# A change to a kernel

A Trainium2 kernel in Tile. Each change is traced through the code before it is run; then its result is given, and at the end why.

## The inputs

From the reference program:

~~~python
kernel_name = 'mk_xattn_seq_d1_seqx_r2_2a8985'
def setup_inputs(seed: int=0):
    np.random.seed(seed)
    _w = jnp.asarray
    def _rec_inputs():
        import jax
        import jax.numpy as jnp
        _rk = jax.random.key(seed)
        x = -0.000125 + 0.9999 * jax.random.normal(jax.random.fold_in(_rk, 1), (8, 1024, 1024), jnp.float32)
        _lenS = 1024 - jax.random.randint(jax.random.fold_in(_rk, 7), (8,), 0, max(1, 1024 // 4) + 1, jnp.int32)
        _lenS2 = 64 - jax.random.randint(jax.random.fold_in(_rk, 8), (8,), 0, max(1, 64 // 4) + 1, jnp.int32)
        _ctx_1024P = jax.random.normal(jax.random.fold_in(_rk, 11), (8, 16, 512), jnp.float32)
        _ctx_1024c = jax.random.dirichlet(jax.random.fold_in(_rk, 511), 0.3 * jnp.ones((16,), jnp.float32), (8, 64))
        _ctx_1024t = jnp.einsum('bsk,bkd->bsd', _ctx_1024c, _ctx_1024P)
        _ctx_1024t = _ctx_1024t * jax.lax.rsqrt(jnp.mean(jnp.square(_ctx_1024t)) + 1e-12) * 0.953939
        ctx_1024 = 4.13588e-05 + 0.999923 * (_ctx_1024t + 0.3 * jax.random.normal(jax.random.fold_in(_rk, 611), (8, 64, 512), jnp.float32))
        return (x, ctx_1024)
    x, ctx_1024 = _rec_inputs()
    def _L0_xattn_setup():
        import jax, jax.numpy as jnp
        import numpy as np
        EPS = 1e-06
        def _rmsnorm(x, w):
            var = jnp.mean(jnp.square(x), axis=-1, keepdims=True)
            return x * jax.lax.rsqrt(var + EPS) * w
        key = jax.random.key(seed)
        ks = jax.random.split(key, 6)
        B, N, M = (4, 2048, 1024)
        d_model, memory_dim = (1024, 512)
        hidden_states = jax.random.normal(ks[0], (B, N, d_model), dtype=jnp.float32)
        memory = jax.random.normal(ks[1], (B, M, memory_dim), dtype=jnp.float32)
        W_mem = jax.random.normal(ks[2], (d_model, memory_dim), dtype=jnp.float32) / np.sqrt(memory_dim)
        W_gate = jax.random.normal(ks[3], (d_model, 2 * d_model), dtype=jnp.float32) / np.sqrt(2 * d_model)
        b_gate = jax.random.normal(ks[4], (d_model,), dtype=jnp.float32) * 0.01
        norm_w = jnp.ones((d_model,), dtype=jnp.float32)
        return {'hidden_states': hidden_states, 'memory': memory, 'W_mem': W_mem, 'W_gate': W_gate, 'b_gate': b_gate, 'norm_w': norm_w}
    _L0_xattn_all = _L0_xattn_setup()
    _L0_xattn_in = {k: v for k, v in _L0_xattn_all.items() if k in ('W_mem', 'W_gate', 'b_gate', 'norm_w')}
    del _L0_xattn_all
    return {'x': x, 'ctx_1024': ctx_1024, 'L0_xattn_W_mem': _L0_xattn_in['W_mem'], 'L0_xattn_W_gate': _L0_xattn_in['W_gate'], 'L0_xattn_b_gate': _L0_xattn_in['b_gate'], 'L0_xattn_norm_w': _L0_xattn_in['norm_w']}
~~~

## The kernel

This version passes the check below. Parts that the changes do not touch are left out, as marked.

~~~python
from contextlib import ExitStack
import concourse.bass as bass
import concourse.tile as tile
from concourse import mybir
from concourse.masks import make_identity
from concourse._compat import with_exitstack
F32 = mybir.dt.float32
AF = mybir.ActivationFunctionType
ALU = mybir.AluOpType
AX = mybir.AxisListType
PSUM = bass.MemoryType.PSUM
DRAM = bass.MemoryType.DRAM
P = 128
# ... lines 14 to 25 left out
):
    nc = tc.nc
    B, N, D = x.shape
    M, E = mem.shape[1:]
    QT = 4 * P
    QPB = N // QT
    NQ = B * QPB
# ... lines 33 to 35 left out
    H = 512
    C = 256
    NPAIR = BM // P
    SCALE = 1.0 / float(D) ** 0.5
    Q4 = D // 4
    B32 = 32
# ... lines 42 to 47 left out
    apool = ctx.enter_context(tc.tile_pool(name="apool", bufs=1))
    rot = ctx.enter_context(tc.tile_pool(name="rot", bufs=2))
    small = ctx.enter_context(tc.tile_pool(name="small", bufs=1))
    ps = ctx.enter_context(tc.tile_pool(name="ps", bufs=1, space=PSUM))
    ps_ctx = ctx.enter_context(tc.tile_pool(name="ps_ctx", bufs=2, space=PSUM))
    dram = ctx.enter_context(tc.tile_pool(name="dram", bufs=1, space=DRAM))
    pin = tc.keep_in_program_order
    def mm(o, lhsT, rhs, start, stop):
        pin(nc.tensor.matmul(o, lhsT, rhs, start=start, stop=stop, skip_group_check=True))
    def tt(eng, o, a, b, op):
        pin(eng.tensor_tensor(o, a, b, op))
    def load(o, i):
        pin(nc.sync.dma_start(o, i))
    def t4k(pool, shape, tag, name):
        return pool.tile(shape, F32, tag=tag, name=name)
# ... lines 63 to 66 left out
    def bank(tag, shape, name):
        return ps.tile(shape, F32, tag=tag, name=name)
# ... lines 69 to 71 left out
    for _ in range(4):
# ... lines 73 to 96 left out
    def load_xq(q):
        b, n0 = q // QPB, (q % QPB) * QT
# ... lines 99 to 102 left out
    R11, R21, R12, R22, T4, T1, T2 = range(7)
    def cut(t):
        names = "abc"[: len(t.shape) - 2]
        return t.rearrange(f"p {' '.join(names)} (g j) -> p {' '.join(names)} g j", j=J)
# ... lines 107 to 150 left out
    pt += [ps_ctx.tile([P, BM], F32, tag="ctx", name=f"pt{k}") for k in (1, 2)]
# ... lines 152 to 155 left out
        pin(nc.scalar.activation(w_main(o, k), w_main(b, k), AF.Copy, scale=-1.0))
    def outer_add(o, h, c):
        rows = rows_by_chunk(w_gate_t[:D, :], KD)[:, 4 * h : 4 * h + 4, c * H : (c + 1) * H]
        pin(nc.gpsimd.dma_start(w_main(o), rows, accum_op=ALU.add))
# ... lines 160 to 166 left out
    KH = KD // 2
# ... lines 168 to 173 left out
    both = [ps_ctx.tile([P, H], F32, tag="ctx", name=f"pm_ctx{t}") for t in range(2)]
# ... lines 175 to 178 left out
    def pm_product(pgs, l, r, start=False, k_first=False):
        if not isinstance(l, tuple):
            l = l[:, 0], l[:, 1]
        order = [(j, k) for j in range(KH) for k in range(2)]
# ... lines 183 to 288 left out
    s1 = t4k(apool, [P, KH, HM], "s1", "mp_s1")
    s2 = t4k(apool, [P, KH, HM], "s2", "mp_s2")
    s3 = t4k(small, [P, KH, HM], "nw", "mp_s3")
    for i in range(2):
        tt(nc.vector, mp_half(s1, i), mp_half(m22, i), by_rows(both[i]), ALU.add)
    for i in range(2):
        tt(nc.vector, mp_half(s3, i), mp_half(m11, i), by_rows(both[i]), ALU.subtract)
    for i in range(2):
        tt(nc.vector, mp_half(s2, i), mp_half(s1, i), m11_banks[i], ALU.subtract)
# ... lines 298 to 303 left out
    sTs, attnTs, scs, mxs, dens, mps, mgs = {}, {}, {}, {}, {}, {}, {}
    def where(q, t=0):
        return q // QPB, (q % QPB) * QT + t * P
    def transpose_x(q, t, half):
        key = q, t // 2, half
        if key not in A:
            A[key] = t4k(
                apool, [P, KH, 2 * P], f"a{t // 2 + 1}{half + 1}", f"a{t // 2 + 1}{half + 1}_{q}"
# ... lines 312 to 319 left out
    def outer_s(q, n):
        a11, a12, a21, a22 = (A.get((q, r, h)) for r in range(2) for h in range(2))
        if n == 3:
            S[q, 3] = a21
            tt(nc.vector, a21, a11, a21, ALU.subtract)
            return
        s = S[q, n] = t4k(apool, [P, KH, 2 * P], f"s{n}", f"s{n}_{q}")
        if n == 1:
            tt(nc.vector, s, a21, a22, ALU.add)
        elif n == 2:
            tt(nc.vector, s, S[q, 1], a11, ALU.subtract)
        else:
            tt(nc.vector, s, a12, S[q, 2], ALU.subtract)
    def left(q, o):
# ... lines 334 to 344 left out
    def inner_s(q, o, part):
        l11, l12, l21, l22 = quarters(left(q, o))
        if part == 0:
            L2[q, o] = t4k(rot, [P, 4, 2, P], "l2", f"l2_{q}_{o}")
        s1, s2, s3, s4 = (L2[q, o][:, i, :, :] for i in range(4))
        sums = (
            (s3, l11, l21, ALU.subtract),
            (s1, l21, l22, ALU.add),
# ... lines 353 to 359 stand in the diff
        tags = ("c", "ed1")
        pst = [bank(t, [P, 2 * P], f"psT{q}_{t}") for t in tags]
        mpb = mps[q // QPB]
        for k in range(KD):
            for g in range(2):
                rows = slice(g * P // 2, (g + 1) * P // 2)
                for r in range(2):
                    mm(
                        pst[g][r * M : (r + 1) * M, :],
# ... lines 369 to 372 left out
                    )
        sT = t4k(apool, [P, 2, P], "s4", f"sT{q}")
        pin(nc.scalar.copy(sT.rearrange("p t c -> p (t c)"), pst[0]))
        sTs[q] = sT, pst[1]
    def add_scores(q):
        sT, part = sTs[q]
        flat = sT.rearrange("p t c -> p (t c)")
        tt(nc.vector, flat, flat, part, ALU.add)
        sTs[q] = sT
    def turn_scores(q):
        sT = sTs.pop(q)
        sc = scs[q] = t4k(small, [P, 2 * P // B32, B32], "x", f"sc{q}")
        pin(nc.vector.transpose(sc.rearrange("p n m -> p (n m)"), sT.rearrange("p t c -> p (t c)")))
        mx = mxs[q] = t4k(small, [P, 2, 8], "mx", f"mx{q}")
        pin(nc.vector.tensor_reduce(mx[:, 0], sc, AX.X, ALU.max))
    def other_half(o, i, scale):
        for g in range(4):
            pin(
                nc.scalar.activation(
                    o[g * B32 : (g + 1) * B32],
                    i[(g ^ 1) * B32 : ((g ^ 1) + 1) * B32],
                    AF.Copy,
                    scale=scale,
                )
            )
    def table(func):
        t = t4k(small, [P, 1], "warm", "warm")
        pin(nc.scalar.activation(t, eps_sb, func))
# ... lines 401 to 412 stand in the diff
                    sc[:, n],
                    AF.Exp,
                    bias=mx[:, 0, n : n + 1],
                    scale=SCALE,
# ... lines 417 to 430 stand in the diff
        at = attnTs[q] = t4k(apool, [P, 8, P], "a11", f"attnT{q}")
        pin(
            nc.vector.transpose(
                at[:, 0:2].rearrange("p t c -> p (t c)"), sc.rearrange("p n m -> p (n m)")
            )
        )
        for g in (1, 0):
            pin(
                nc.scalar.copy(
# ... lines 440 to 451 stand in the diff
        else:
            mps[b] = shared()[1][:, 4 * P :].rearrange("p (k m) -> p k m", m=M)
        load(mps[b], mpd[:, :, b * M : (b + 1) * M])
    def load_mg(b):
        mgs[b] = t4k(small, [P, D], "mg", f"mg{b}")
        for g in range(2):
            load(mgs[b][g * M : (g + 1) * M, :], mgd[g, b * M : (b + 1) * M, :])
    steady = []
    def shared():
        if not steady:
            steady.extend(t4k(rot, [P, D], "u", f"steady{i}") for i in range(2))
        return steady
    def ext(o):
        return outer_b[o][:, :, H:]
    def ext_outer(o, b, eng):
        def part(h, c):
            return mps[b][:, KH * h : KH * (h + 1), B32 * c : B32 * (c + 1)]
        e = ext(o)
        if o in (1, 2, 3):
            pin(nc.scalar.copy(e, part(o != 1, o == 3)))
        elif o == 4:
            tt(eng, e, part(1, 0), part(1, 1), ALU.subtract)
            tt(eng, e, e, part(0, 1), ALU.add)
            tt(eng, e, e, part(0, 0), ALU.subtract)
        else:
            tt(eng, e, part(o != 5, 1), part(0, o != 5), ALU.subtract)
            if o == 6:
                tt(eng, e, e, part(0, 0), ALU.add)
    def ext_inner(o, eng):
# ... lines 481 to 483 left out
        t4, t1, t2 = (inner_t[o][:, i, :, C:] for i in range(3))
        for e, a, b in ((t1, r12, r11), (t2, r22, t1), (t4, r21, t2), (r12, r22, r12)):
            tt(eng, e, a, b, ALU.subtract)
# ... lines 487 to 499 left out
    def rows(b):
        return t4k(apool, [P, 2, Q4], "s2", f"rows{b}")
    def store_rows(b, t):
        for i in range(4):
            load(
                mgd[0, b * M : (b + 1) * M, i * Q4 : (i + 1) * Q4].rearrange(
# ... lines 506 to 509 left out
    def first_rows():
        t = spare[:, 0, :, :]
        for h in range(2):
            pin(
                nc.vector.transpose(
                    chunks(t, KD)[:, h * KH : (h + 1) * KH], mpT[0][h][:, :, 0:M]
# ... lines 516 to 528 left out
    def second_left(l, t, pre=None):
        l11, l12, l21, l22 = quarters(l)
        p11, p12, _, p22 = (l11, l12, l21, l22) if pre is None else pre
# ... lines 532 to 540 left out
    def preload_left(l, pgs):
        l11, l12, l21, l22 = quarters(l)
        halves = [pg.rearrange("p (h k c) -> p h k c", k=2, c=P)[:, h] for pg in pgs for h in range(2)]
        p22, p11, p12 = (preload(pg, a) for pg, a in zip(halves, (l22, l11, l12)))
        return p11, p12, None, p22
    def second_product(left, right, pgs, zs, hooks):
        l11, l12, l22, s1, s2, s3, s4 = left
# ... lines 548 to 551 left out
        def product(o, l, r, start=False):
            for k in range(2):
                mm(o, l[:, k, :], r[k] if isinstance(r, list) else r[:, k, :], start and k == 0, k == 1)
# ... lines 555 to 686 left out
    for part in range(2):
# ... lines 688 to 696 left out
    lt3 = const.tile([P, 6, C], F32, tag="it2", name="mg_left3")
# ... lines 698 to 701 left out
    w6_banks = [preload(pg, w_main(6, k)) for k, pg in enumerate((*up, both[0]))]
# ... lines 703 to 707 left out
    for k, pg in enumerate(w6_banks):
        tt(nc.vector, w_main(4, k), w_main(2, k), pg, ALU.subtract)
    for o, n in ((6, 0), (6, 1), (6, 2), (6, 3), (4, 0)):
        inner_sum(nc.gpsimd, o, n)
    def last_w4():
        tt(nc.vector, w_main(4, 3), w_main(2, 3), both[1], ALU.subtract)
# ... lines 714 to 717 left out
    def a21_sum():
        S[0, 1] = t4k(apool, [P, KH, 2 * P], "s1", "s1_0")
# ... lines 720 to 737 left out
    due, beside = {}, {}
    def at(slot, fn, *args):
        due.setdefault(slot, []).append(lambda: fn(*args))
    def mid(key, fn, *args):
        beside.setdefault(key, []).append(lambda: fn(*args))
    ORDER = (1, 6, 7, 5, 4, 2, 3)
    SLOTS = 49
    def plan(q):
        t0 = SLOTS * q
        nxt = q + 1 < NQ
        if q == 0:
            for t, fn, *args in FIRST:
                at(t, fn, *args)
        if not nxt:
            at(t0, transpose_x, q, 0, 1)
            at(t0 + 1, transpose_x, q, 1, 1)
            at(t0 + 8, outer_s, q, 3)
            at(t0 + 18, outer_s, q, 4)
        for i, o in enumerate(ORDER):
            for part, t in enumerate(INNER):
                if i + 1 < len(ORDER):
                    at(t0 + 7 * i + t, inner_s, q, ORDER[i + 1], part)
# ... lines 760 to 768 stand in the diff
            at(t0 + 24, add_bias, mgd[1, M:, :])
        if not nxt:
            for t, fn, *args in LAST:
                at(t0 + t, fn, *args)
            return
        for t, fn, *args in NEXT_X if q + 2 < NQ else NEXT_X[:8]:
            at(t0 + t, fn, q + 1, *args)
        if q + 2 < NQ:
            at(t0 + LOAD_X, load_xq, q + 2)
        if q % QPB == 0 and q:
            at(t0 + 30, load_mg, q // QPB)
        if (q + 2) % QPB == 0 and q + 2 < NQ:
            at(t0 + LOAD_MP, load_mp, (q + 2) // QPB)
        if (q + 1) % QPB == 0:
            b = (q + 1) // QPB
            at(t0 + TURN_MP, turn_mp, b)
            at(t0 + TURN_MP + 1, store_mp, b)
# ... lines 786 to 792 stand in the diff
    LOAD_MP = 43
    TURN_MP = 14
    for o in (2, 3):
        w1_place(o)
    slot = 0
    def step():
        nonlocal slot
        for fn in due.pop(slot, ()):
            fn()
    def load_nw():
        nonlocal nw_sb
        nw_sb = t4k(small, [P, D], "nw", "nw_sb")
# ... lines 805 to 809 left out
    def rows_of(a, q, t):
        b, n0 = where(q, t)
        return a[b, n0 : n0 + P, :].rearrange("p (h c) -> p h c", c=H)
    def gated(q, t, h, pc):
        g = half_of(q, t, h)
        tt(nc.vector, g, g, pc, ALU.mult)
    def sigmoid(q, t, h):
        g = half_of(q, t, h)
        pin(nc.scalar.activation(g, g, AF.Sigmoid))
    def residual(q, t):
        pin(nc.gpsimd.dma_start(main(q, t), rows_of(x, q, t), accum_op=ALU.add))
    rst = {}
    def square(q, t):
        if t % 2 == 0:
            rst[q, t // 2] = t4k(rot, [P, 2], "ss", f"ss{q}_{t // 2}")
        ss = rst[q, t // 2]
        junk = t4k(apool, [P, 2, H], "s2", f"junk{q}_{t}")
# ... lines 827 to 831 left out
    def root(q, row):
        ss = rst[q, row]
        pin(nc.scalar.activation(ss, ss, AF.Sqrt, bias=eps_sb, scale=1.0 / D))
        pin(nc.vector.reciprocal(ss, ss))
    def norm(q, t, h):
# ... lines 837 to 839 left out
        if 2 * t + h in BY_SCALAR:
            scaled = ps_ctx.tile([P, H], F32, tag="ctx", name=f"scaled{q}_{t}_{h}")
            pin(nc.scalar.activation(scaled, g, AF.Copy, scale=r))
            tt(nc.vector, g, scaled, w, ALU.mult)
        else:
            pin(nc.vector.scalar_tensor_tensor(g, g, r, w, ALU.mult, ALU.mult))
# ... lines 846 to 850 left out
    def sm_max(q):
        mx = mxs[q] = t4k(small, [P, 3, 4], "mx4", f"mx4_{q}")
        two = mx[:, 1:, :].rearrange("p n t -> p (n t)").rearrange("p (t n) -> p t n", n=2)
        for t in range(4):
            pin(nc.vector.tensor_reduce(two[:, t], score_of(q, t), AX.X, ALU.max))
        pin(nc.vector.tensor_reduce(mx[:, 0], two, AX.X, ALU.max))
        pin(nc.vector.tensor_scalar(mx[:, 0], mx[:, 0], -SCALE, None, ALU.mult))
        table(AF.Exp)
    def sm_exp(q, t):
        mx = mxs[q]
        if t == 0:
            dens[q] = t4k(small, [P, 4], "den4", f"den4_{q}")
        pin(
            nc.scalar.activation(
                score_of(q, t),
                score_of(q, t),
                AF.Exp,
                bias=mx[:, 0, t : t + 1],
                scale=SCALE,
                accum_out=dens[q][:, t : t + 1],
            )
        )
    def sm_turn(q, t):
        if t == 0:
            scs[q] = t4k(small, [P, 4, 2, B32], "x", f"xt{q}")
            pin(nc.vector.reciprocal(dens[q], dens[q]))
        s = score_of(q, t)
        pin(nc.scalar.activation(s, s, AF.Copy, scale=dens[q][:, t : t + 1]))
        pin(nc.vector.transpose(scs[q][:, t], s))
    def sm_place(q, g):
        if g == 0:
            attnTs[q] = shared()[1][:, : 4 * P].rearrange("p (t c) -> p t c", c=P)
        for n in range(2):
            pin(
                nc.scalar.copy(
                    attnTs[q][B32 * n : B32 * (n + 1), :, B32 * g : B32 * (g + 1)],
                    scs[q][B32 * g : B32 * (g + 1), :, n, :],
                )
            )
    def sm_double(q, g):
        at_ = attnTs[q]
        pin(nc.scalar.copy(at_[M:P, 2 * g : 2 * g + 2, :], at_[0:M, 2 - 2 * g : 4 - 2 * g, :]))
    xl, halves = {}, {}
    def load_last():
        b, n0 = where(NQ - 1)
        tl = t4k(xqpool, [P, 4, D], "xq", "xl")
        load(tl, x[b, n0 : n0 + QT, :].rearrange("(t p) d -> p t d", p=P))
        for t in range(4):
            xl[t] = tl[:, t, :]
    def half(t, h):
        return half_of(NQ - 1, t, h)
# ... lines 902 to 914 stand in the diff
            halves[t] = t4k(small, [P, 3], f"halves{t}", f"halves{t}"), h
        ss, _ = halves[t]
        junk = t4k(apool, [P, H], "s2", f"junk_{t}_{h}")
        pin(nc.scalar.activation(junk, half(t, h), AF.Square, accum_out=ss[:, h : h + 1]))
        if first:
            pin(
                nc.scalar.activation(
                    ss[:, 2:3], ss[:, h : h + 1], AF.Identity, bias=eps_sb, scale=1.0 / D
                )
            )
    def last_root(t):
        ss, first = halves[t]
        h = 1 - first
# ... lines 928 to 932 left out
    def last_inverse(t):
        rstd = halves[t][0][:, 2:3]
        pin(nc.vector.reciprocal(rstd, rstd))
    def last_weigh(t, h):
        g = half(t, h)
        tt(nc.gpsimd, g, g, nw_sb[:, h * H : (h + 1) * H], ALU.mult)
    def last_norm(eng, t, h, weighed=False):
        b, n0 = where(NQ - 1, t)
        rstd = halves[t][0][:, 2:3]
        cols = slice(h * H, (h + 1) * H)
        g = half(t, h)
        if eng is nc.scalar:
            pin(nc.scalar.activation(g, g, AF.Copy, scale=rstd))
        elif weighed:
            pin(nc.vector.tensor_scalar(g, g, rstd, None, ALU.mult))
        else:
            pin(
                nc.vector.scalar_tensor_tensor(g, g, rstd, nw_sb[:, cols], ALU.mult, ALU.mult)
            )
        load(out[b, n0 : n0 + P, cols], g)
    def blocks(q, row, r, h):
        t = 2 * row + r
        if (q, t) not in O:
            O[q, t] = t4k(gpool, [P, 2, HX], "gate", f"gate{q}_{t}")
        o = O[q, t][:, h, : H if q + 1 == NQ else HX]
        return o.rearrange("p (g n j) -> p n g j", n=2, j=J)
    SUMS = {
        1: [((0, 0), None)],
        6: [((0, 1), (0, 0))],
        7: [((1, 0), (0, 1))],
        5: [((1, 1), (1, 0)), ((0, 1), (0, 1))],
        4: [((1, 0), (1, 0))],
# ... lines 965 to 994 stand in the diff
        for dst, src in SUMS[o]:
            if src is None:
                continue
            if u3 is not None:
                d, a = blocks(q, dst[0], 1, dst[1]), blocks(q, src[0], 1, src[1])
                tt(nc.gpsimd, d, a, both_n(u3), ALU.add)
            if u4 is not None:
                d, a = blocks(q, dst[0], 0, dst[1]), blocks(q, src[0], 0, src[1])
                tt(nc.gpsimd, d[:, 1], a[:, 1], cut(u4), ALU.add)
    def fin_ed(q, o, ed, u3, n=None):
        for dst, src in SUMS[o][n] if n is not None else SUMS[o]:
            d = blocks(q, dst[0], 1, dst[1])
            tt(nc.vector, d, both_n(u3) if src is None else d, cut(ed), ALU.add)
    def fin_af(q, o, af, u4, n=None):
        af = cut(af)
        for dst, src in SUMS[o][n] if n is not None else SUMS[o]:
            d = blocks(q, dst[0], 0, dst[1])
            if src is None:
                pin(nc.scalar.copy(d[:, 0], af[:, 0]))
                tt(nc.vector, d[:, 1], cut(u4), af[:, 1], ALU.add)
            elif src == dst:
                tt(nc.vector, d, d, af, ALU.add)
# ... lines 1017 to 1028 stand in the diff
        step()
        product(ed[:, 0], l22, T4, False)
        step()
        product(ed[:, 1], s1, T1, False)
        tt(nc.vector, u4, u2, ed[:, 1], ALU.add)
        pre(q, o, None, u4)
        last_weigh(1, 0)
        tt(nc.vector, d, d, cut(ed), ALU.add)
        sigmoid(q, 1, 1)
        step()
        product(apart, s4, R22, False)
        tt(nc.vector, a[:, 1], a[:, 1], cut(apart), ALU.add)
        pin(nc.scalar.activation(a[:, 1], a[:, 1], AF.Sigmoid))
        step()
        product(af[:, 0], l12, R21, False)
        tt(nc.vector, a[:, 0], a[:, 0], cut(af)[:, 0], ALU.add)
        pin(nc.scalar.activation(a[:, 0], a[:, 0], AF.Sigmoid))
        table(AF.Sqrt)
        for t in (1, 0):
            gated(q, t, 1, pcs[t])
            last_add(nc.vector, t, 1)
        for t in (1, 0):
            last_square(t, 1)
            last_root(t)
            last_inverse(t)
            last_norm(nc.vector, t, 1)
            if t:
                last_norm(nc.vector, t, 0, True)
            else:
                last_norm(nc.scalar, t, 0)
    BLOCKS = [(t, h) for t in range(4) for h in range(2)]
    seeds = {}
    def seed(q, n, eng=None, tag="ctx"):
        t, h = BLOCKS[n]
# ... lines 1063 to 1075 stand in the diff
            for k in TOKENS:
                mm(g[k, :], at_[M:P, t ^ 2, k], mg[M:P, cols], False, True)
            pin(nc.scalar.activation(half_of(q, t, h), g, AF.Sigmoid))
# ... lines 1079 to 1084 stand in the diff
        return C if q + 1 == NQ else CX
    def wide_post(q, o, u3, u4):
        n = columns(q)
        for dst, _ in SUMS[o]:
            if u3 is not None:
                d = blocks(q, dst[0], 1, dst[1])
                u = cut(u3[:, :n]).unsqueeze(1).to_broadcast([P, 2, n // J, J])
                tt(nc.gpsimd, d, d, u, ALU.add)
            if u4 is not None:
                d = blocks(q, dst[0], 0, dst[1])[:, 1]
                tt(nc.gpsimd, d, d, cut(u4), ALU.add)
    def wide_fin(q, o, ps_, r, n):
        ps_ = cut(ps_[:, : columns(q)])
        for dst, src in SUMS[o]:
            d = blocks(q, dst[0], r, dst[1])[:, n]
            if src is None:
                pin(nc.scalar.copy(d, ps_))
            else:
# ... lines 1103 to 1109 stand in the diff
        l11, l12, l21, l22 = quarters(left(q, o))
        s1, s2, s3, s4 = (L2[q, o][:, i, :, :] for i in range(4))
        us = [shared()[0][:, CX * i : CX * (i + 1)] for i in range(3)]
        first = q == 0 and o == ORDER[0]
        n = columns(q)
        def whole(s):
            if s == T2:
                return inner_t[o][:, T2 - T4].rearrange("p k c -> p (k c)")[:, :H]
            rows = w1[0][:, 0].rearrange("p c x -> p (c x)")[:, : 2 * H]
            return rows.rearrange("p (g n j) -> p n g j", n=2, j=J)[:, 1]
        def product(out, lhsT, s, start, full=False):
            nonlocal slot
            step()
            for k in range(2):
                if full and k == 0:
                    w = whole(s)
                    mm(out if s == T2 else cut(out), lhsT[:, k, :], w, start, False)
                else:
                    w = w_op(o, s, n == CX)[:, k]
                    mm(cut(out[:, :n]), lhsT[:, k, :], w, start and k == 0, k == 1)
            slot += 1
        def one(tag):
            return bank(tag, [P, H], f"{tag}_{q}_{o}")
        def copy(dst, src):
            pin(nc.scalar.copy(dst[:, :n], src[:, :n]))
        if q and o == 5:
            phase(q)
        af0 = one("c" if first else "af0")
        product(af0, l11, R11, True)
        if first:
            copy(us[0], af0)
            ed1, kb, kc, ed0, af1 = (one(t) for t in ("ed1", "b", "af1", "ed0", "af0"))
        else:
            kb = one("b")
            copy(kb, af0)
        if not first:
            kc = one("c")
        product(kc, s3, R12, True, first)
        if not first:
            u3 = us[turns[0] % 3]
            turns[0] += 1
            copy(u3, kc)
        product(kb, s2, T2, first, first)
        if first:
            tt(nc.vector, us[0], us[0], kb[:, :CX], ALU.add)
            u3 = us[1]
            tt(nc.vector, u3, us[0], kc[:, :CX], ALU.add)
        else:
            ed1 = one("ed1")
            copy(ed1, kb)
            ed0 = one("ed0")
            copy(ed0, kb)
        product(af0, l12, R21, False)
        wide_fin(q, o, af0, 0, 0)
        product(ed1, s1, T1, first)
        if first:
            u4 = us[2]
            tt(nc.vector, u4, us[0], ed1[:, :CX], ALU.add)
        else:
            u4 = None
            af1 = one("af1")
            copy(af1, ed1)
        wide_fin(q, o, ed1, 1, 1)
        product(ed0, l22, T4, first)
        wide_fin(q, o, ed0, 1, 0)
        wide_post(q, o, u3, None)
        product(af1, s4, R22, first)
        wide_fin(q, o, af1, 0, 1)
        if first:
            wide_post(q, o, None, u4)
# ... lines 1180 to 1194 left out
        (23, inner_sum, nc.vector, 2, 3),
        (23, inner_sum, nc.vector, 3, 1),
        (29, ext_update, 2, 0, nc.vector),
        (30, inner_sum, nc.vector, 3, 3),
        (34, inner_sum, nc.gpsimd, 3, 2),
        (39, ext_update, 3, 0, nc.vector),
    )
    LAST = (
# ... lines 1203 to 1215 stand in the diff
        (16, 6, nc.vector),
        (35, 7, nc.gpsimd),
        (54, 5, nc.gpsimd),
        (67, 4, nc.gpsimd),
        (68, 2, nc.gpsimd),
        (88, 3, nc.gpsimd),
    )
    VISITS = (
        (1, sm_max),
        (4, sm_exp, 0),
        (5, sm_exp, 1),
        (6, sm_exp, 2),
        (6, sm_exp, 3),
        (8, sm_turn, 0),
        (9, sm_turn, 1),
        (10, sm_turn, 2),
        (10, sm_turn, 3),
        (12, seed, 0),
        (12, sm_place, 0),
        (12, sm_place, 1),
        (13, sm_place, 2),
        (15, sm_place, 3),
        (15, sm_double, 0),
        (20, sm_double, 1),
        (20, seed, 1),
        (21, residual, 0),
        (22, residual, 1),
        (24, residual, 3),
        (26, residual, 2),
        (26, square, 0),
        (31, square, 1),
        (35, root, 0),
        (39, norm, 1, 0),
        (39, square, 2),
        (40, norm, 0, 0),
        (40, square, 3),
        (41, norm, 0, 1),
        (41, root, 1),
        (43, norm, 1, 1),
        (52, norm, 2, 0),
        (52, norm, 2, 1),
# ... lines 1257 to 1262 stand in the diff
        (31, transpose_x, 1, 0),
        (34, transpose_x, 3, 0),
        (35, transpose_x, 2, 1),
        (35, transpose_x, 3, 1),
        (38, outer_s, 1),
        (41, outer_s, 2),
        (46, transpose_x, 0, 1),
        (48, transpose_x, 1, 1),
        (50, outer_s, 3),
        (60, outer_s, 4),
    )
    PCS = "af0", "c", "ed0", "ed1"
    PRE = "ctx", "ctx", "b", "af1"
    def outer_product(q, o):
# ... lines 1277 to 1294 stand in the diff
        pin(nc.scalar.copy(p1, af[:, 0]))
        step()
        kb = bank("b", [P, C], f"kB{q}_{o}")
        product(kb, s2, T2, True)
        tt(nc.vector, u2, p1, kb, ALU.add)
        step()
        kc = bank("c", [P, C], f"kC{q}_{o}")
# ... lines 1302 to 1421 stand in the diff
        step()
def kernel(x, ctx_1024, L0_xattn_W_mem, L0_xattn_W_gate, L0_xattn_b_gate, L0_xattn_norm_w):
    import numpy as np
    import concourse.bacc as bacc
    from concourse.bass_utils import run_bass_kernel_spmd
    nc = bacc.Bacc("TRN2", target_bir_lowering=False, num_devices=1)
    arrays = {
        "in_x": np.ascontiguousarray(x),
# ... lines 1430 to 1435 left out
    args = [
        nc.dram_tensor(n, a.shape, mybir.dt.from_np(a.dtype), kind="ExternalInput").ap()
        for n, a in arrays.items()
    ]
    args.append(nc.dram_tensor("out_0", tuple(np.shape(x)), F32, kind="ExternalOutput").ap())
    with tile.TileContext(nc) as tc:
        tile_gated_cross_attention_rmsnorm(tc, *args)
    r = run_bass_kernel_spmd(nc, [arrays], core_ids=[0])
    return r.results[0]["out_0"]
~~~

## The check

Each version is built for the chip and then run in the instruction-level simulator with its race detector on. The run must end, and the outputs must be finite and agree with the reference within bounds. A version can fail by a data race, a semaphore race, a deadlock, NaN or inf, wrong values, a read of memory that it has not written, or a refusal by the build. The simulator fills memory that was never written with NaN and refuses most reads of bytes that still belong to an earlier tile. Tile gives a tile its slot at its first write; tiles of one tag take their slots in the order in which the code first writes them, while other ready work may be reordered; a deadlock over slots is found when the kernel is built.

## Change 1, to the kernel above

~~~diff
--- before.py
+++ after.py
@@ -353,7 +353,7 @@
             (s2, s1, l11, ALU.subtract),
             (s4, l12, s2, ALU.subtract),
         )
-        order = (1, 2, 0, 3) if q + 1 == NQ and o in ORDER[3:] else (0, 1, 2, 3)
+        order = (1, 2, 0, 3) if q + 1 == NQ and o in ORDER[5:] else (0, 1, 2, 3)
         for i in order[2 * part : 2 * part + 2]:
             tt(nc.gpsimd, *sums[i])
     def scores(q):
@@ -401,12 +401,13 @@
     def softmax_max(q):
         mx = mxs[q]
         other_half(mx[:, 1], mx[:, 0], -SCALE)
-        table(AF.Exp)
-    def softmax_exp(q):
-        sc, mx = scs[q], mxs.pop(q)
-        den = dens[q] = t4k(small, [P, 2, 8], "den", f"den{q}")
-        pin(nc.vector.scalar_tensor_tensor(mx[:, 0], mx[:, 0], -SCALE, mx[:, 1], ALU.mult, ALU.min))
-        for n in range(8):
+    def softmax_exp(q, n0):
+        sc, mx = scs[q], mxs[q]
+        if n0 == 0:
+            dens[q] = t4k(small, [P, 2, 8], "den", f"den{q}")
+            pin(nc.vector.scalar_tensor_tensor(mx[:, 0], mx[:, 0], -SCALE, mx[:, 1], ALU.mult, ALU.min))
+        den = dens[q]
+        for n in range(n0, n0 + 2):
             pin(
                 nc.scalar.activation(
                     sc[:, n],
@@ -417,14 +418,16 @@
                     accum_out=den[:, 0, n : n + 1],
                 )
             )
+    def softmax_half(q):
+        den = dens[q]
         other_half(den[:, 1], den[:, 0], 1.0)
     def softmax_sum(q):
         den = dens[q]
         tt(nc.vector, den[:, 0], den[:, 0], den[:, 1], ALU.add)
         pin(nc.vector.reciprocal(den[:, 0], den[:, 0]))
-    def softmax_scale(q):
-        sc, den = scs[q], dens.pop(q)
-        for n in range(8):
+    def softmax_scale(q, n0):
+        sc, den = scs[q], dens[q]
+        for n in range(n0, n0 + 2):
             pin(nc.scalar.activation(sc[:, n], sc[:, n], AF.Copy, scale=den[:, 0, n : n + 1]))
     def turn_attn(q):
         sc = scs.pop(q)
@@ -440,12 +443,11 @@
                     at[g * M : (g + 1) * M, 2:4, :], at[(1 - g) * M : (2 - g) * M, 0:2, :]
                 )
             )
-    def upper(left):
-        return left ^ 2 if left < 4 else left
+    def upper(t):
+        return t ^ 2
     def attn_difference(q):
         at = attnTs[q]
-        tt(nc.gpsimd, at[M:P, 4:6, :], at[M:P, 2:4, :], at[M:P, 0:2, :], ALU.subtract)
-        tt(nc.gpsimd, at[M:P, 6:8, :], at[M:P, 0:5:4, :], at[M:P, 1:6:4, :], ALU.subtract)
+        tt(nc.gpsimd, at[M:P, 4, :], at[M:P, 2, :], at[M:P, 3, :], ALU.subtract)
     def load_mp(b):
         if b == 0:
             mps[b] = t4k(small, [P, KD, M], "nw", f"mpb{b}")
@@ -760,9 +762,9 @@
                 elif nxt:
                     at(t0 + 7 * i + t, inner_s, q + 1, ORDER[0], part)
         if q:
-            for t, fn, *args in VISITS:
-                at(t0 + (t if nxt else min(t, LATEST)), fn, q - 1, *args)
-            at(t0 + SIGMOID, table, AF.Sigmoid)
+            for t, fn, *args in VISITS if nxt else FINAL:
+                at(t0 + t, fn, q - 1, *args)
+            at(t0 + (SIGMOID if nxt else SIGMOID_LAST), table, AF.Sigmoid)
         if q == 0:
             at(t0 + 40, load_nw)
             at(t0 + 18, add_bias, mgs[0][M:P, :])
@@ -786,7 +788,7 @@
             if b * QPB + 1 < NQ:
                 for t, o, eng in SCORES_IN:
                     at(t0 + t, ext_update, o, b, eng)
-    LATEST = 46
+    SIGMOID_LAST = 18
     LOAD_X = 51
     INNER = 1, 1
     SIGMOID = 18
@@ -902,13 +904,6 @@
     def last_add(eng, t, h, cols=slice(0, H)):
         g = half(t, h)[:, cols]
         tt(eng, g, g, xl[t][:, h * H : (h + 1) * H][:, cols], ALU.add)
-    def last_gated(t, h, pc):
-        gated(NQ - 1, t, h, pc)
-        last_add(nc.vector, t, h)
-        if t > 1 and t in halves:
-            at(slot + (2 if t == 3 else 1), last_square, t, h)
-        else:
-            last_square(t, h)
     def last_square(t, h):
         first = t not in halves
         if first:
@@ -965,30 +960,25 @@
         2: [((0, 0), (0, 0))],
         3: [((0, 1), (0, 1))],
     }
-    EXT = {5: (1, 1, 2), 4: (1, 0, 2), 2: (0, 0, 0), 3: (0, 1, 4)}
-    SECOND = {4: 5, 3: 2}
-    NEG = {4: 6, 3: 7}
+    EXT = {2: (0, 0), 3: (0, 1)}
     TOKENS = slice(0, P // 2), slice(P // 2, P)
     sets = 1
-    held = {}
     def visit(q, o, r, pc, k, k1=None):
-        row, h, g = EXT[o]
+        row, h = EXT[o]
         at_, mg = attnTs[q], mgs[q // QPB]
-        second = o in SECOND
         cols = slice(h * H, (h + 1) * H)
         for t in TOKENS:
             mm(pc[t, :], at_[0:M, 2 * row + r, t], mg[0:M, cols], True, True)
-        if second and r == 0:
-            for n, left in ((0, g + r), (1, NEG[o])):
+        if k1 is not None:
+            for n, left in ((0, upper(r)), (1, 4)):
                 part = mg[M:P, cols].rearrange("p (g n j) -> p n g j", n=2, j=J)[:, n]
-                apart = n == 1 and k1 is not None
                 for t in TOKENS:
-                    dst = k1[t] if apart else k[t, n]
-                    mm(cut(dst), at_[M:P, upper(left), t], part, apart, True)
+                    dst = k1[t] if n else k[t, n]
+                    mm(cut(dst), at_[M:P, left, t], part, n == 1, True)
         else:
             for t in TOKENS:
                 part = mg[M:P, cols].rearrange("p (g n j) -> p n g j", n=2, j=J)
-                mm(cut(k)[t], at_[M:P, upper(g + r), t], part, second, True)
+                mm(cut(k)[t], at_[M:P, upper(r), t], part, o == ORDER[-1], True)
     def both_n(u):
         return cut(u).unsqueeze(1).to_broadcast([P, 2, C // J, J])
     def pre(q, o, u3, u4):
@@ -1017,12 +1007,6 @@
             else:
                 tt(nc.vector, d[:, 0], blocks(q, src[0], 0, src[1])[:, 0], af[:, 0], ALU.add)
                 tt(nc.vector, d[:, 1], d[:, 1], af[:, 1], ALU.add)
-    def gate(q, t, h, pc, w):
-        sigmoid(q, t, h)
-        if q + 1 == NQ:
-            at(slot + w, last_gated, t, h, pc)
-        else:
-            at(slot + w, gated, q, t, h, pc)
     def last_products(product, l12, l22, s1, s4, af, apart, ed, pcs, u2, u4):
         q, o = NQ - 1, 3
         a, d = blocks(q, 0, 0, 1), blocks(q, 0, 1, 1)
@@ -1063,13 +1047,15 @@
         pool = ps_ctx if tag == "ctx" else ps
         g = seeds[q, n] = pool.tile([P, H], F32, tag=tag, name=f"seed{q}_{n}")
         pin((eng or nc.scalar.copy)(g, half_of(q, t, h)))
-    def attention(q, pcs, tags):
+    def attention(q, pcs, tags, blocks_=None):
         at_, mg = attnTs[q], mgs[q // QPB]
         ahead = len(tags)
-        for n in range(2, ahead):
-            seed(q, n, None, tags[n])
-        for n, (t, h) in enumerate(BLOCKS):
-            g, pc = seeds.pop((q, n)), pcs[n]
+        todo = BLOCKS if blocks_ is None else blocks_
+        first = BLOCKS.index(todo[0])
+        for n in range(first + 2, first + ahead):
+            seed(q, n, None, tags[n % ahead])
+        for n, (t, h) in enumerate(todo, first):
+            g, pc = seeds.pop((q, n)), pcs[n % len(PCS)]
             cols = slice(h * H, (h + 1) * H)
             for k in TOKENS:
                 mm(pc[k, :], at_[0:M, t, k], mg[0:M, cols], True, True)
@@ -1079,6 +1065,8 @@
             if n + ahead < len(BLOCKS):
                 seed(q, n + ahead, nc.vector.tensor_copy if n in BY_VECTOR else None, tags[n % ahead])
             gated(q, t, h, pc)
+            if q + 1 == NQ:
+                last_add(nc.vector, t, h)
     BY_SCALAR = 5,
     BY_VECTOR = 1,
     def columns(q):
@@ -1103,7 +1091,7 @@
                 tt(nc.vector, d, blocks(q, src[0], r, src[1])[:, n], ps_, ALU.add)
     def phase(q):
         pcs = [bank(t, [P, H], f"pcs{q}_{t}") for t in PCS]
-        attention(q - 1, [pcs[n % len(PCS)] for n in range(8)], PRE)
+        attention(q - 1, pcs, PRE)
     turns = [0]
     def wide_product(q, o):
         nonlocal slot
@@ -1203,13 +1191,38 @@
         (4, load_last),
         (7, scores, NQ - 1),
         (8, add_scores, NQ - 1),
-        (14, turn_scores, NQ - 1),
-        (21, softmax_max, NQ - 1),
-        (22, softmax_exp, NQ - 1),
-        (25, softmax_sum, NQ - 1),
-        (25, softmax_scale, NQ - 1),
+        (9, turn_scores, NQ - 1),
+        (11, softmax_max, NQ - 1),
+        (12, softmax_exp, NQ - 1, 0),
+        (13, softmax_exp, NQ - 1, 2),
+        (14, softmax_exp, NQ - 1, 4),
+        (15, softmax_exp, NQ - 1, 6),
+        (16, softmax_half, NQ - 1),
+        (19, softmax_sum, NQ - 1),
+        (22, softmax_scale, NQ - 1, 0),
+        (23, softmax_scale, NQ - 1, 2),
+        (24, softmax_scale, NQ - 1, 4),
+        (25, softmax_scale, NQ - 1, 6),
         (27, turn_attn, NQ - 1),
-        (28, attn_difference, NQ - 1),
+        (29, attn_difference, NQ - 1),
+        (33, seed, NQ - 1, 4),
+        (34, seed, NQ - 1, 5),
+        (36, last_square, 2, 0),
+        (37, last_square, 2, 1),
+        (38, last_square, 3, 0),
+        (39, last_square, 3, 1),
+        (41, last_root, 2),
+        (41, last_root, 3),
+        (42, last_weigh, 2, 0),
+        (42, last_weigh, 2, 1),
+        (42, last_inverse, 2),
+        (42, last_weigh, 3, 0),
+        (42, last_weigh, 3, 1),
+        (42, last_inverse, 3),
+        (44, last_norm, nc.scalar, 2, 0),
+        (44, last_norm, nc.scalar, 2, 1),
+        (44, last_norm, nc.scalar, 3, 0),
+        (44, last_norm, nc.scalar, 3, 1),
     )
     SCORES_IN = (
         (10, 1, nc.gpsimd),
@@ -1257,6 +1270,43 @@
         (57, norm, 3, 0),
         (58, norm, 3, 1),
     )
+    FINAL = (
+        (1, sm_max),
+        (4, sm_exp, 0),
+        (5, sm_exp, 1),
+        (6, sm_exp, 2),
+        (6, sm_exp, 3),
+        (8, sm_turn, 0),
+        (9, sm_turn, 1),
+        (10, sm_turn, 2),
+        (10, sm_turn, 3),
+        (12, seed, 0),
+        (12, sm_place, 0),
+        (12, sm_place, 1),
+        (13, sm_place, 2),
+        (15, sm_place, 3),
+        (15, sm_double, 0),
+        (20, sm_double, 1),
+        (20, seed, 1),
+        (22, residual, 0),
+        (22, residual, 1),
+        (23, residual, 3),
+        (24, residual, 2),
+        (27, square, 0),
+        (28, square, 1),
+        (30, square, 2),
+        (31, square, 3),
+        (32, root, 0),
+        (33, norm, 0, 0),
+        (33, norm, 0, 1),
+        (33, root, 1),
+        (34, norm, 1, 0),
+        (34, norm, 1, 1),
+        (35, norm, 2, 0),
+        (35, norm, 2, 1),
+        (36, norm, 3, 0),
+        (36, norm, 3, 1),
+    )
     NEXT_X = (
         (23, transpose_x, 0, 0),
         (31, transpose_x, 2, 0),
@@ -1277,18 +1327,16 @@
         nonlocal slot, sets
         l11, l12, l21, l22 = quarters(left(q, o))
         s1, s2, s3, s4 = (L2[q, o][:, i, :, :] for i in range(4))
-        nxt = q + 1 < NQ
         af = bank(f"af{sets}", [P, 2, C], f"af{q}_{o}")
         ed = bank(f"ed{sets}", [P, 2, C], f"ed{q}_{o}")
         sets ^= 1
-        second = o in SECOND
-        alone = not nxt and o in (2, 3)
+        ends = o == ORDER[-1]
         def product(out, lhsT, s, start):
             nonlocal slot
             for k in range(2):
                 mm(cut(out), lhsT[:, k, :], w_op(o, s)[:, k], start and k == 0, k == 1)
             slot += 1
-        ut = shared()[o == 4].rearrange("p (i c) -> p i c", c=C)
+        ut = shared()[0].rearrange("p (i c) -> p i c", c=C)
         p1, u2, u3, u4 = (ut[:, i, :] for i in range(4))
         step()
         product(af[:, 0], l11, R11, True)
@@ -1302,120 +1350,49 @@
         product(kc, s3, R12, True)
         tt(nc.vector, u3, u2, kc, ALU.add)
         pre(q, o, u3, None)
-        if second:
-            if alone:
-                pcs = [bank(t, [P, H], f"pc{q}_{o}_{r}") for r, t in enumerate("bc")]
-            else:
-                f = SECOND[o]
-                faf, fed, fu3, fu4 = held.pop((q, f))
-                frow, fh, _ = EXT[f]
-                fp = [bank(t, [P, H], f"pc{q}_{f}_{r}") for r, t in enumerate("bc")]
-                pcs = [ps_ctx.tile([P, H], F32, tag="ctx", name=f"pc{q}_{o}_{r}") for r in range(2)]
-                visit(q, f, 0, fp[0], faf)
-                visit(q, f, 1, fp[1], fed)
-            if alone:
-                apart = ps_ctx.tile([P, C], F32, tag="ctx", name="apart")
-                visit(q, o, 0, pcs[0], af, apart)
-            else:
-                visit(q, o, 0, pcs[0], af)
+        if ends:
+            pcs = [bank(t, [P, H], f"pc{q}_{o}_{r}") for r, t in enumerate("bc")]
+            apart = ps_ctx.tile([P, C], F32, tag="ctx", name="apart")
+            visit(q, o, 0, pcs[0], af, apart)
             visit(q, o, 1, pcs[1], ed)
-        for fn in beside.pop((q, o, 0), ()):
-            fn()
-        if second and not alone:
-            one = slice(0, 1)
-            fin_af(q, f, faf, fu4, one)
-            gate(q, 2 * frow, fh, fp[0], 0)
-            fin_ed(q, f, fed, fu3, one)
-            gate(q, 2 * frow + 1, fh, fp[1], 1)
-            rest = slice(1, 2)
-            fin_af(q, f, faf, fu4, rest)
-            fin_ed(q, f, fed, fu3, rest)
-        for fn in beside.pop((q, o, 1), ()):
-            fn()
-        for fn in beside.pop((q, o), ()):
-            fn()
-        if second and alone:
+        for n in (0, 1, None):
+            for fn in beside.pop((q, o, n), ()):
+                fn()
+        if ends:
             last_products(product, l12, l22, s1, s4, af, apart, ed, pcs, u2, u4)
             return
         step()
-        product(ed[:, 0], l22, T4, not second)
+        product(ed[:, 0], l22, T4, True)
         step()
         product(ed[:, 1], s1, T1, False)
         tt(nc.vector, u4, u2, ed[:, 1], ALU.add)
         pre(q, o, None, u4)
-        first = o in SECOND.values() and not alone
-        if first:
-            held[q, o] = af, ed, u3, u4
-        elif not alone:
-            fin_ed(q, o, ed, u3)
-        if second:
-            row, h, _ = EXT[o]
-            gate(q, 2 * row + 1, h, pcs[1], 1)
         step()
         product(af[:, 1], s4, R22, False)
         step()
         product(af[:, 0], l12, R21, False)
-        if alone:
-            pcs = [ps_ctx.tile([P, H], F32, tag="ctx", name=f"pc{q}_{o}_{r}") for r in range(2)]
-            visit(q, o, 0, pcs[0], af)
-            visit(q, o, 1, pcs[1], ed)
-            fin_af(q, o, af, u4)
-            sigmoid(q, 0, 0)
-            fin_ed(q, o, ed, u3)
-            at(slot + 1, sigmoid, q, 1, 0)
-            at(slot + 1, gated, q, 0, 0, pcs[0])
-            at(slot + 2, last_add, nc.vector, 0, 0)
-            mid((q, 3), last_square, 0, 0)
-            mid((q, 3), gated, q, 1, 0, pcs[1])
-            mid((q, 3), last_add, nc.vector, 1, 0)
-            mid((q, 3), last_square, 1, 0)
-            mid((q, 3), last_weigh, 0, 0)
-        elif not first:
-            fin_af(q, o, af, u4)
-        if second:
-            at(slot + 1, gate, q, 2 * row, h, pcs[0], 1 if nxt else 2)
-        if second and not nxt:
-            c, d = 2 * row, 2 * row + 1
-            at(slot + 2, last_weigh, c, h ^ 1)
-            at(slot + 3, last_root, d)
-            at(slot + 6, last_root, c)
-            at(slot + 6, last_weigh, c, h)
-            at(slot + 7, last_weigh, d, 1)
-            at(slot + 7, last_weigh, d, 0)
-            at(slot + 7, last_inverse, d)
-            at(slot + 7, last_inverse, c)
-            at(slot + 9, last_norm, nc.scalar, c, 1)
-            at(slot + 9, last_norm, nc.scalar, c, 0)
-            at(slot + 9, last_norm, nc.scalar, d, 1)
-            at(slot + 9, last_norm, nc.scalar, d, 0)
-        elif second:
-            c, d = 2 * row, 2 * row + 1
-            for t in (d, c):
-                at(slot + 5, residual, q, t)
-            if row == 0:
-                when = (22, 23, -1, None, 33, -2) if q + 2 < NQ else (17, 18, 20, 22, 24, -1)
-            else:
-                when = (17, 18, 22, 24, 29, 31)
-            at(slot + when[0], square, q, c)
-            at(slot + when[1], square, q, d)
-            for w_, (t, h_) in zip(when[2:], ((c, 0), (c, 1), (d, 0), (d, 1))):
-                if w_ is None:
-                    mid((q + 1, 4), norm, q, t, h_)
-                elif w_ < 0:
-                    mid((q + 1, 4, 0) if w_ == -1 else (q + 1, 3), norm, q, t, h_)
-                else:
-                    at(slot + w_, norm, q, t, h_)
+        pcs = [ps_ctx.tile([P, H], F32, tag="ctx", name=f"pc{q}_{o}_{r}") for r in range(2)]
+        visit(q, o, 0, pcs[0], af)
+        visit(q, o, 1, pcs[1], ed)
+        fin_af(q, o, af, u4)
+        sigmoid(q, 0, 0)
+        fin_ed(q, o, ed, u3)
+        at(slot + 1, sigmoid, q, 1, 0)
+        at(slot + 1, gated, q, 0, 0, pcs[0])
+        at(slot + 2, last_add, nc.vector, 0, 0)
+        mid((q, 3, None), last_square, 0, 0)
+        mid((q, 3, None), gated, q, 1, 0, pcs[1])
+        mid((q, 3, None), last_add, nc.vector, 1, 0)
+        mid((q, 3, None), last_square, 1, 0)
+        mid((q, 3, None), last_weigh, 0, 0)
         del L2[q, o]
-    for q in range(NQ - 1):
+    for q in range(NQ):
         plan(q)
-        for o in ORDER:
+        for o in ORDER[: 7 if q + 1 < NQ else 5]:
             wide_product(q, o)
-    plan(NQ - 1)
-    for o in ORDER[:3]:
-        wide_product(NQ - 1, o)
-    phase(NQ - 1)
+    attention(NQ - 1, [bank(t, [P, H], f"pcs_{t}") for t in PCS], PRE, BLOCKS[4:])
     sets = 0
-    for o in ORDER[3:]:
+    for o in ORDER[5:]:
         outer_product(NQ - 1, o)
     while due:
         slot = min(due)
~~~

### Trace

1. The hunks in the diff's order:
 - `inner_s`: the `order` condition now covers ORDER[5:].
 - `softmax_exp` and `softmax_scale` are split in pairs. `softmax_half` is new, and `table(AF.Exp)` leaves `softmax_max`. Tags "den", "mx", "x".
 - `upper` is simplified, and `attn_difference` now writes only at[M:P, 4] (tag "a11").
 - `plan`: the last q uses FINAL in place of VISITS clamped by LATEST, and SIGMOID_LAST is 18.
 - `last_gated` and `gate` are removed. EXT, SECOND, NEG and `held` are cut down, and `visit` is rewritten.
 - `attention` takes a block list and calls `last_add`. `phase` passes four pcs.
 - LAST is retimed: `turn_scores` moves from 14 to 9, `softmax_max` from 21 to 11. Seeds 4 and 5 and the row-1 tail are new.
 - FINAL is a new table.
 - `outer_product` handles only o = 2 and 3. The main loop runs five wide products for the last q, then `attention` on BLOCKS[4:], then two outer products.

2. Slot arithmetic. x is (8, 1024, 1024) and QT is 512, so QPB = 2, NQ = 16 and the last q is 15. A wide product has seven `product` calls, each with `step()` and `slot += 1`. From t0 = 49*15 = 735 the five wide products take offsets 0-6, 7-13, 14-20, 21-27 and 28-34. The outer products begin at 35.

3. Does `inner_s` leave any term unwritten? Parts 0 and 1 both run at offset 7*i+1 (`INNER = 1, 1`). Order (0,1,2,3) or (1,2,0,3) writes all four sums, and s2 (index 2) follows s1 (index 1) in both. Closed by `for i in order[2 * part : 2 * part + 2]`.

4. Do the new attention operands agree? at[M:P] entries 2 and 3 hold tokens 0 and 1, from the copy of `at[(1 - g) * M ..., 0:2, :]`. The new entry 4 is at2 - at3, token 0 minus token 1. `visit` for o = 3 uses `(0, upper(r))`, entry 2 for r = 0, and `(1, 4)`. Entry 4 is written at 29 by `attn_difference` and read after 42. The old version also needed differences between rows, because o = 4 and o = 5 were outer products; row 1 now goes through `attention`, so those terms fall away.

5. Do the seeds cover the second `attention` call? `first` is 4 and `ahead` is 4. Seeds 4 and 5 come from LAST at 33 and 34. The loop `range(6, 8)` makes 6 and 7 with tags[2] = "b" and tags[3] = "af1". `n + ahead < len(BLOCKS)` is false from n = 4 up, and `pcs[n % len(PCS)]` uses 0 to 3. Every pop finds its key. Row 1 has had its last update by then, since SUMS[2] and SUMS[3] name only row 0.

6. Is q = 14 finished before its output steps? `phase(15)` runs in the o = 5 product before the step at 21. Seeds 0 and 1 are at 12 and 20, `sm_double` at 15 and 20, residuals from 22, squares from 27, roots at 32 and 33, and norms after those. The orders hold.

7. The retimed `turn_scores` touches tag "x". Two tiles share this tag in `small`, which is opened with `bufs=1`:
 `scs[q] = t4k(small, [P, 4, 2, B32], "x", f"xt{q}")` in `sm_turn`, and
 `sc = scs[q] = t4k(small, [P, 2 * P // B32, B32], "x", f"sc{q}")` in `turn_scores`.
 Both are 1024 bytes per partition, with one slot between them. For t0 = 735 the tiles are xt14 and sc15.

8. Are their lives disjoint? The uses in program order:
 - offset 8: `sm_turn(14, 0)`, vector transpose, first write of xt14;
 - offset 9: `sm_turn(14, 1)` from FINAL, then `turn_scores(15)` from LAST (FINAL is appended earlier in `plan`): vector transpose, first write of sc15;
 - offset 10: `sm_turn(14, 2)` and `sm_turn(14, 3)`, vector transposes into xt14;
 - offsets 12, 12, 13, 15: `sm_place(14, 0..3)`, scalar copies reading xt14.
 So sc15 is first written while xt14 still has two writes and all its reads to come.

9. Was the old spacing the same? There `turn_scores` was at 14, after every `sm_turn` (8 to 10). Only `sm_place(14, 3)` at 15 came later, two ScalarE copies. The vector transpose of sc15 could wait for it: between 14 and 15 ScalarE has `copy(kb, af0)`, fed by TensorE with a bank whose vector readers precede slot 14. That overlap is one wait with no cycle. The new one differs in kind.

10. Can VectorE get past it now? The slot of "x" is freed only when all accessors of xt14 are done. The transpose for sc15 must wait for the transposes of `sm_turn(14, 2)` and `(14, 3)`. All are wrapped in `pin`, which is `tc.keep_in_program_order`, and all run on VectorE, whose queue the Trainium skill (PSUM page) describes as strict FIFO. They stand behind sc15's transpose, so the wait can never be met.

11. Could a different vector order save it? Suppose the offset-10 transposes went first. `softmax_max(15)` at 11 issues ScalarE `other_half(mx[:, 1], mx[:, 0], -SCALE)`, which needs `tensor_reduce(mx[:, 0], sc, ...)` on sc15, which needs xt14 released, which needs the `sm_place(14, *)` copies on ScalarE. Those are pinned after `other_half`. A second cycle remains, independent of the first.

12. Could the second tile take its slot without a release? Tile assigns the slot at first write, and with one buffer the earlier tile must be released. First writes on one tag follow code order, so sc15 cannot go before xt14 either, and xt14's first write has already been placed.

13. Remaining places. `us` and `ut` both use `shared()[0]`, and attnTs[14] lives in `shared()[1]`, so they do not overlap. `mid((q, 3, None), ...)` keys are drained by `for n in (0, 1, None)`. `wide_product` for q = 15 has n = C, matching `blocks` with width H. `dens` and `mxs` are no longer popped, which only leaves dictionary entries. No other fault appears on the printed lines.

14. Weighing. The data paths of the rewritten attention hold. The tag "x" overlap is met at offset 9 of the last q on every schedule that keeps the pinned order, and even a looser vector order leaves the ScalarE cycle. The forecast is that the build reports a deadlock over the single "x" slot between xt14 and sc15.

Verdict before the run: it deadlocks (chance of passing: 4 in 100).

### Result

The version deadlocked.

~~~text
DeadlockException: Deadlock detected!
Tile sc15_7169 (needed by I-7170, InstStreamTranspose from kernel.py::385) is waiting for a slot of tag 'x' of pool 'small' (bufs=1); all of that tag's slots are held by xt14_7157.
If the tiles on a line above must be live at the same time, raise bufs= for their tag or give some of them another tag.
  line 1418, in kernel: with tile.TileContext(nc) as tc:
~~~

## Trying a fix

Steps 8 to 11 found it: sc15 waits for the one 'x' slot held by xt14. Its write must follow `sm_place(14, 3)`. Same slip, against step 5: `seed` 4 at 33 precedes the o = 4 `wide_fin` of af1 at 34, which still updates block (2, 0).

~~~diff
--- before.py
+++ after.py
@@ -1192,11 +1192,11 @@
         (7, scores, NQ - 1),
         (8, add_scores, NQ - 1),
-        (9, turn_scores, NQ - 1),
-        (11, softmax_max, NQ - 1),
-        (12, softmax_exp, NQ - 1, 0),
-        (13, softmax_exp, NQ - 1, 2),
-        (14, softmax_exp, NQ - 1, 4),
-        (15, softmax_exp, NQ - 1, 6),
-        (16, softmax_half, NQ - 1),
+        (15, turn_scores, NQ - 1),
+        (16, softmax_max, NQ - 1),
+        (16, softmax_exp, NQ - 1, 0),
+        (16, softmax_exp, NQ - 1, 2),
+        (17, softmax_exp, NQ - 1, 4),
+        (17, softmax_exp, NQ - 1, 6),
+        (17, softmax_half, NQ - 1),
         (19, softmax_sum, NQ - 1),
         (22, softmax_scale, NQ - 1, 0),
@@ -1206,5 +1206,4 @@
         (27, turn_attn, NQ - 1),
         (29, attn_difference, NQ - 1),
-        (33, seed, NQ - 1, 4),
         (34, seed, NQ - 1, 5),
         (36, last_square, 2, 0),
@@ -1391,4 +1390,5 @@
         for o in ORDER[: 7 if q + 1 < NQ else 5]:
             wide_product(q, o)
+    seed(NQ - 1, 4)
     attention(NQ - 1, [bank(t, [P, H], f"pcs_{t}") for t in PCS], PRE, BLOCKS[4:])
     sets = 0
~~~

FINAL is planned before LAST, so at 15 every access of xt14 precedes sc15's first write in code, and the release needs nothing behind it. The transpose still precedes `outer_s` 4 at 18, which likely reuses sT15's tag. No space is added. Seed 4 now follows the last o = 4 update and takes a 'ctx' slot beside seed 5. The risk is another fault that the deadlock hid, in the new tail or in left-out lines. Chance of passing: 80 in 100.

The patched version passed the check.

The run confirms that the deadlock is gone; the patched version was not run on a chip. The patch cures the fault, giving up the early `turn_scores`, now at 15, and the one pair of exponentials per slot. "must follow `sm_place(14, 3)`" holds for the time of the write while sc15 keeps tag "x", but not for its place in the code: the starting kernel has `turn_scores` at 14, before `sm_place` 3 at 15, and passes. The code needs `turn_scores` after the last `sm_turn`, and `softmax_max` after the last `sm_place`; another tag is another place to mend. The need of the `seed` hunk rests on reading the code.

## Why change 1 failed

The rule comes from the code and the message: with `bufs=1`, a tile's first write waits for the last use of the earlier tile on its tag. Under pinned order, no such use may stand behind that write on the same engine, nor on another engine behind an instruction that waits for that write.

Before the change, offset 14 came after every `sm_turn`. Only the ScalarE copies of `sm_place` 3 at offset 15 remained, and VectorE could wait for them.

On a chip. The build stops while the instructions are being ordered, so no program exists and nothing reaches a chip.

The trace in hindsight. The forecast was right. Steps 8 to 10 decided it.

Step 13's "no longer popped, which only leaves dictionary entries" is true, since both are stored under q. Keeping them is also required: `softmax_exp` now reads `mxs[q]` in four calls, and `softmax_scale` reads `dens[q]` in four.

Step 5's "Row 1 has had its last update by then" holds at offset 35, where the second `attention` begins, but not where seed 4 is copied at 33. Seed 4 is block (2, 0), and on the printed lines `wide_fin(q, o, af1, 0, 1)` for o = 4 still adds to that block after the product at 34. So step 13's "No other fault appears on the printed lines" and step 14's "The data paths of the rewritten attention hold" are false too. This has no part in the deadlock. The patched version copies seed 4 after that update.

The message does not tell the vector cycle of step 10 from the ScalarE cycle of step 11, since either leaves sc15 waiting for xt14; the vector cycle follows from the pinned code order. Neither cycle is run separately. The patched version has neither: `turn_scores` at 15 comes after the last `sm_place`, and `softmax_max` at 16 after both.

To carry over. When a schedule table moves a tile's first write earlier, list every access of the other tile on its tag by slot. With `bufs=1` and pinned order, no remaining read or write of the old tile may stand behind the new first write on the same engine, nor behind any instruction that itself waits for the new tile. A remaining use on another engine is harmless when neither it nor anything ahead of it there waits, directly or through another engine, for the new tile or for an instruction behind its first write.
